# A change to a kernel

A Trainium2 kernel in raw Bass. Each change is traced through the code before it is run; then its result is given, and at the end why.

## The reference

~~~python
import numpy as np
import jax
import jax.numpy as jnp
def _softmax(x, axis=-1):
    return jax.nn.softmax(x, axis=axis)
def _gelu(x):
    return jax.nn.gelu(x, approximate=True)
def _silu(x):
    return jax.nn.silu(x)
def _sigmoid(x):
    return jax.nn.sigmoid(x)
def _layernorm(x, axis=-1, eps=1e-05):
    m = jnp.mean(x, axis=axis, keepdims=True)
    v = jnp.var(x, axis=axis, keepdims=True)
    return (x - m) / jnp.sqrt(v + eps)
def _scatter_add(tgt, idx, src, axis=0):
    return tgt.at[idx].add(src)
def _segment_sum(src, seg, n):
    return jax.ops.segment_sum(src, seg, n)
kernel_name = 'mk_rec_standalone_d1_rec_r8_bad525'
def setup_inputs(seed: int=0):
    np.random.seed(seed)
    _w = jnp.asarray
    def _rec_inputs():
        import jax
        import jax.numpy as jnp
        _rk = jax.random.key(seed)
        r_feat_emb = -0.000292821 + 1.00034 * jax.random.normal(jax.random.fold_in(_rk, 1), (2048, 32, 64), jnp.float32)
        return r_feat_emb
    r_feat_emb = _rec_inputs()
    def _L0_rec_setup():
        import jax, jax.numpy as jnp
        import numpy as np
        EMB_DIM = 64
        NUM_FIELDS = 32
        NUM_PAIRS = NUM_FIELDS * (NUM_FIELDS - 1) // 2
        D1 = 256
        BATCH = 256
        key = jax.random.key(seed)
        k1, k2, k3 = jax.random.split(key, 3)
        feat_emb = jax.random.normal(k1, (BATCH, NUM_FIELDS, EMB_DIM), dtype=jnp.float32)
        lim_k = float(np.sqrt(6.0 / (EMB_DIM + EMB_DIM)))
        kernel = jax.random.uniform(k2, (EMB_DIM, NUM_PAIRS, EMB_DIM), minval=-lim_k, maxval=lim_k, dtype=jnp.float32)
        lim_w = float(np.sqrt(6.0 / (NUM_PAIRS + D1)))
        W = jax.random.uniform(k3, (D1, NUM_PAIRS), minval=-lim_w, maxval=lim_w, dtype=jnp.float32)
        b = jnp.zeros((D1,), dtype=jnp.float32)
        return {'feat_emb': feat_emb, 'kernel': kernel, 'W': W, 'b': b}
    _L0_rec_all = _L0_rec_setup()
    _L0_rec_in = {k: v for k, v in _L0_rec_all.items() if k in ('kernel', 'W', 'b')}
    del _L0_rec_all
    return {'r_feat_emb': r_feat_emb, 'L0_rec_kernel': _L0_rec_in['kernel'], 'L0_rec_W': _L0_rec_in['W'], 'L0_rec_b': _L0_rec_in['b']}
def reference(r_feat_emb, L0_rec_kernel, L0_rec_W, L0_rec_b):
    import jax
    import jax.numpy as jnp
    def _L0_rec_ref(feat_emb, kernel, W, b):
        import jax, jax.numpy as jnp
        import numpy as np
        EMB_DIM = 64
        NUM_FIELDS = 32
        NUM_PAIRS = NUM_FIELDS * (NUM_FIELDS - 1) // 2
        D1 = 256
        BATCH = 256
        num_fields = feat_emb.shape[1]
        rows, cols = np.triu_indices(num_fields, k=1)
        p = feat_emb[:, rows, :]
        q = feat_emb[:, cols, :]
        pij = jnp.einsum('bpe,dpe,bpd->bp', p, kernel, q)
        return pij @ W.T + b
    y = _L0_rec_ref(r_feat_emb, L0_rec_kernel, L0_rec_W, L0_rec_b)
    return y
_drawn_inputs = setup_inputs
def setup_inputs(seed=0):
    import zlib
    import numpy as np
    out = dict(_drawn_inputs(seed))
    spreads = {'L0_rec_b': (0.0, 0.728)}
    factors = {}
    for name, (base, spread) in spreads.items():
        noise = np.random.default_rng([zlib.crc32(name.encode()), seed]).standard_normal(out[name].shape)
        drawn = base * np.exp(spread * noise) if base else spread * noise
        out[name] = jnp.asarray(drawn.astype(out[name].dtype))
    for name, factor in factors.items():
        out[name] = (out[name] * factor).astype(out[name].dtype)
    return out
~~~

## The kernel

This version passes the check below.

~~~python
from contextlib import ExitStack
import concourse.bass as bass
import numpy as np
from concourse import mybir
F32 = mybir.dt.float32
F32R = mybir.dt.float32r
ALU = mybir.AluOpType
ACT = mybir.ActivationFunctionType
BATCH, FIELDS, EMB, OUT = 2048, 32, 64, 256
PAIRS = FIELDS * (FIELDS - 1) // 2
COLS = 512
TILES = BATCH // COLS
QUADS = FIELDS // 4
MOVING_SLOTS = 12
TERM_RING = 3
PRODUCT_RING = 16
PAIR_RING = 4
GROUP = 4
WEIGHT_RING = 4
RAW_RING = 4
SUM_GROUP = 4
SUM_LAG = 3
UNFOLDED = (28,)
PER_BANK = 32
def plan_units():
    units = []
    def quads(v):
        for u in range(v):
            units.extend([("quad", u, 4 * v + t) for t in range(4)])
    quads(4)
    quads(3)
    units += [("ab", 4, None), ("ab", 3, None), ("cc", 4, 3), ("ab", 5, None)]
    quads(5)
    quads(2)
    units += [("ab", 2, None), ("cc", 5, 2), ("ab", 6, None), ("ab", 0, None)]
    quads(6)
    quads(1)
    units += [("ab", 1, None), ("cc", 6, 1), ("ab", 7, None), ("cc", 0, 7)]
    quads(7)
    return units
UNITS = plan_units()
N = len(UNITS)
GROUPS = N // GROUP
SUM_GROUPS = N // SUM_GROUP
BANKS = -(-N // PER_BANK)
MOVING_FIELDS = [(16, 8, 4), (17, 9, 5), (18, 10, 6), (19, 11, 7), (12, 24, 28), (13, 25), (14, 26),
                 (15, 27), (20, 2), (21, 1, 29), (22, 30), (23, 3, 31)]
PAIR_QUADS = [4, 3, 5, 2, 6, 0, 1, 7]
TERM_SLOT = [n % TERM_RING for n in range(N - 1)] + [(N - 3) % TERM_RING]
PRODUCT_SLOT = [n % PRODUCT_RING for n in range(N)]
WEIGHT_SLOT = [g % WEIGHT_RING for g in range(GROUPS)]
def free_after(slots, n):
    before = [m for m in range(len(slots)) if slots[m] == slots[n] and m < n]
    return before[-1] + 1 if before else max(m for m in range(len(slots)) if slots[m] == slots[n]) + 1 - len(slots)
def sums_after(n):
    if n % SUM_GROUP < SUM_GROUP - 1:
        return []
    g = n // SUM_GROUP
    if g < SUM_LAG:
        return {0: [SUM_GROUPS - 2], 1: [SUM_GROUPS - 1], 2: []}[g] if EARLY else [g - SUM_LAG + SUM_GROUPS]
    return [g - SUM_LAG, g - SUM_LAG + 1] if EARLY and g == SUM_GROUPS - 1 else [g - SUM_LAG]
EARLY = SUM_GROUPS * SUM_GROUP % PRODUCT_RING != 0
def chunk_fields(unit, c):
    kind, v, w = unit
    if kind == "quad":
        return (w,)
    if kind == "ab":
        return ((4 * v + 3,), (4 * v + 1, 4 * v + 3))[c]
    return (4 * (v, w)[c] + 2,)
def fields_of(unit):
    return chunk_fields(unit, 0) + chunk_fields(unit, 1)
FIRST_USE = {j: min(n for n in range(N) if j in fields_of(UNITS[n])) for j in range(1, FIELDS)}
LAST_USE = {j: max(n for n in range(N) if j in fields_of(UNITS[n])) for j in range(1, FIELDS)}
QUAD_USES = [[n for n in range(N) if UNITS[n][:2] == ("quad", u)] for u in range(QUADS - 1)]
PAIR_USES = [[n for n in range(N) if UNITS[n][0] != "quad" and v in UNITS[n][1:]] for v in PAIR_QUADS]
def pair_index(i, j):
    return i * (FIELDS - 1) - i * (i - 1) // 2 + j - i - 1
def unit_pairs(unit):
    kind, v, w = unit
    if kind == "quad":
        return [(4 * v + t, w) for t in range(4)]
    if kind == "ab":
        return [(4 * v, 4 * v + 3), (4 * v + 1, 4 * v + 3), (4 * v + 2, 4 * v + 3), (4 * v, 4 * v + 1)]
    return [(4 * q + t, 4 * q + 2) for q in (v, w) for t in range(2)]
def chunk_columns(unit, c):
    pairs = [pair_index(i, j) for i, j in unit_pairs(unit)]
    if unit[0] == "quad":
        return [(pair, 32 * c + e) for pair in pairs for e in range(32)]
    return [(pair, e) for pair in pairs[2 * c:2 * c + 2] for e in range(EMB)]
SEL_WIDTH = 60
def selectors():
    sel = np.zeros((128, 3, SEL_WIDTH), np.float32)
    for t in range(4):
        sel[32 * t:32 * t + 32, 0, 28 + t] = 1
    for t in range(2):
        sel[64 * t:64 * t + 64, 1, 28 + t] = 1
        sel[64 * t:64 * t + 64, 2, 30 + t] = 1
    return sel
def row_of(n):
    return n // PER_BANK, n % 4, 4 * (n % PER_BANK // 4)
def pair_slots():
    slots = np.full((BANKS, 128), -1)
    for n, unit in enumerate(UNITS):
        k, q, r = row_of(n)
        slots[k, 32 * q + r:32 * q + r + 4] = [pair_index(i, j) for i, j in unit_pairs(unit)]
    return slots
LOADS = sorted(range(FIELDS // 2), key=lambda p: min(FIRST_USE[j] for j in (2 * p, 2 * p + 1) if j))
MADE = [j for p in LOADS for j in (2 * p, 2 * p + 1) if j]
RANK = {j: n for n, j in enumerate(MADE)}
def fields_in(p):
    return [j for j in (2 * p, 2 * p + 1) if j]
def moving_slot(j):
    return next(s for s, fields in enumerate(MOVING_FIELDS) if j in fields)
def slot_free(j):
    fields = MOVING_FIELDS[moving_slot(j)]
    at = fields.index(j)
    return LAST_USE[fields[at - 1]] + 1 - (0 if at else N)
CUT = N - 16
LEAD = 12
SPACING = 2
DUE = {}
for j in reversed(MADE):
    needed = min(FIRST_USE[i] for i in fields_in(j // 2)) - LEAD
    DUE[j] = min([needed] + [DUE[i] - SPACING for i in MADE[RANK[j] + 1:RANK[j] + 2]])
for j in MADE:
    DUE[j] = max([slot_free(j), DUE[j], -LEAD] + [DUE[i] for i in MADE[:RANK[j]]])
def in_window(due):
    return (due, 0) if due < CUT else (due - N, 1)
QUAD_GROUPS = [g for g in range(SUM_GROUPS) if UNITS[SUM_GROUP * g][0] == "quad"]
FOLDED = [g for g in QUAD_GROUPS if g not in UNFOLDED]
FOLDED_FIRST = [g for g in FOLDED if g >= 25 or g % 2]
def low_by_vector(j):
    return j // 2 in (3, 7, 11, 13)
def split_by_vector(g):
    return g < 3 or g % 4 == 0
def bass_pair_interactions(nc, x, x_quads, x_pairs, k, wt, bias, sel, out):
    with ExitStack() as ctx:
        def sb(name, shape, dt=F32):
            return ctx.enter_context(nc.sbuf_tensor(name, shape, dt))
        def sem(name):
            return ctx.enter_context(nc.semaphore(name))
        weights = sb("weights", [128, WEIGHT_RING, GROUP * 256], F32R)
        raw_k = sb("raw_k", [128, RAW_RING, GROUP * 256])
        raw_x = sb("raw_x", [128, 2, 2, COLS])
        moving = sb("moving", [128, MOVING_SLOTS, 2, COLS], F32R)
        quad_x = sb("quad_x", [128, QUADS - 1, 2, COLS])
        pair_x = sb("pair_x", [128, PAIR_RING, 2, COLS])
        products = sb("products", [128, PRODUCT_RING, 2, COLS])
        pair_sums = sb("pair_sums", [128, BANKS, COLS])
        wt_sb = raw_k[:, RAW_RING - 1, :].rearrange("p (k o) -> p k o", k=BANKS)
        bias_sb = sb("bias_sb", [128, 2])
        sel_sb = sb("sel_sb", [128, 3, SEL_WIDTH])
        y_sb = sb("y_sb", [128, COLS])
        split_k = nc.dram_tensor("split_k", [GROUPS, 128, GROUP * 256], F32).ap()
        terms = [ctx.enter_context(nc.psum_tensor(f"terms{i}", [128, 2, COLS], F32)) for i in range(TERM_RING)]
        sums = ctx.enter_context(nc.psum_tensor("sums", [128, COLS], F32))
        y_ps = ctx.enter_context(nc.psum_tensor("y_ps", [128, COLS], F32))
        consts_landed = sem("consts_landed")
        w_landed = sem("w_landed")
        raw_k_landed = [sem(f"raw_k_landed{i}") for i in range(RAW_RING)]
        raw_x_landed = [sem(f"raw_x_landed{i}") for i in range(2)]
        weights_landed = [sem(f"weights_landed{i}") for i in range(WEIGHT_RING)]
        split_stored = [sem(f"split_stored{i}") for i in range(WEIGHT_RING)]
        quad_x_landed = [sem(f"quad_x_landed{i}") for i in range(QUADS - 1)]
        pair_x_landed = [sem(f"pair_x_landed{i}") for i in range(PAIR_RING)]
        weights_rounded = sem("weights_rounded")
        weights_split = sem("weights_split")
        weights_split_dve = sem("weights_split_dve")
        highs_ready = sem("highs_ready")
        lows_ready = sem("lows_ready")
        lows_ready_dve = sem("lows_ready_dve")
        terms_ready = sem("terms_ready")
        products_ready = sem("products_ready")
        folds_ready = sem("folds_ready")
        groups_summed = sem("groups_summed")
        sums_ready = sem("sums_ready")
        sums_saved = sem("sums_saved")
        y_ready = sem("y_ready")
        y_saved = sem("y_saved")
        y_stored = sem("y_stored")
        def wait(eng, s, tile, per_tile, more):
            if isinstance(tile, int):
                if per_tile * tile + more > 0:
                    eng.wait_ge(s, per_tile * tile + more)
            else:
                eng.wait_ge(s, tile * per_tile + more)
        def wait_split(eng, g):
            mine = sum(split_by_vector(f) == split_by_vector(g) for f in range(g + 1))
            eng.wait_ge(weights_split_dve if split_by_vector(g) else weights_split, mine)
        def wait_lows(eng, tile, fields):
            for s in (lows_ready, lows_ready_dve):
                mine = [j for j in MADE if low_by_vector(j) == (s is lows_ready_dve)]
                last = [mine.index(j) for j in fields if j in mine]
                if last:
                    wait(eng, s, tile, len(mine), max(last) + 1)
        def wait_folded(eng, tile, g):
            if isinstance(tile, int) and tile == 0:
                eng.wait_ge(folds_ready, FOLDED_FIRST.index(g) + 1)
            else:
                wait(eng, folds_ready, tile, len(FOLDED), len(FOLDED_FIRST) - len(FOLDED) + FOLDED.index(g) + 1)
        def each_tile(eng, one_tile):
            one_tile(0, True)
            with eng.Fori(1, TILES) as tile:
                one_tile(tile, False)
        def low_operands(j):
            at = moving_slot(j)
            return (moving[:, at, 1, :], raw_x[:, LOADS.index(j // 2) % 2, j % 2, :], moving[:, at, 0, :].bitcast(F32))
        block = ctx.enter_context(nc.Block())
        @block.sync
        def _(sp):
            def one_tile(tile, first):
                todo = []
                for g in range(GROUPS):
                    raw_due = {0: -N, 1: -9, 2: -8, 3: -7}.get(g, GROUP * (g - 5) + 2)
                    todo.append((raw_due if first else GROUP * free_after(WEIGHT_SLOT, g), 2, "k", g))
                for n, p in enumerate(LOADS):
                    if first and n < 2:
                        due = (-N + 1, -10)[n]
                    else:
                        due = max(DUE[max(1, 2 * p)] - 4, DUE[fields_in(LOADS[n - 2])[-1]] - (0 if n > 1 else N))
                    todo.append((due, 4, "x", n))
                for u in range(QUADS - 1):
                    todo.append((QUAD_USES[u][0] - 16 + 2 * u if first else QUAD_USES[u][-1] + 1 - N, 1, "quad", u))
                for a in range(QUADS):
                    todo.append((PAIR_USES[a][0] - 16, 1, "pair", a))
                for _, _, kind, a in sorted(todo):
                    if kind == "k" and first:
                        if a >= RAW_RING:
                            wait_split(sp, a - RAW_RING)
                        for h in range(2):
                            sp.dma_start(raw_k[64 * h:64 * h + 64, a % RAW_RING, :], k[a]).then_inc(raw_k_landed[a % RAW_RING], 16)
                    elif kind == "k":
                        sp.wait_ge(split_stored[a % WEIGHT_RING], 16 * WEIGHT_SLOT.count(a % WEIGHT_RING))
                        wait(sp, terms_ready, tile, N, GROUP * free_after(WEIGHT_SLOT, a))
                        sp.dma_start(weights[:, a % WEIGHT_RING, :].bitcast(F32), split_k[a]).then_inc(weights_landed[a % WEIGHT_RING], 16)
                    elif kind == "x":
                        at = (tile * FIELDS + 2 * LOADS[a]) * EMB * COLS
                        source = x[at:at + 2 * EMB * COLS] if first else x[bass.ds(sp.snap(at), 2 * EMB * COLS)]
                        if a > 1:
                            wait_lows(sp, tile, fields_in(LOADS[a - 2]))
                        else:
                            wait(sp, terms_ready, tile, N, max(FIRST_USE[j] for j in fields_in(LOADS[a - 2])) + 1 - N)
                        for h in range(2):
                            sp.dma_start(raw_x[64 * h:64 * h + 64, a % 2], source.rearrange("(f e b) -> e f b", f=2, b=COLS)
                                         ).then_inc(raw_x_landed[a % 2], 16)
                    elif kind == "quad":
                        wait(sp, products_ready, tile, N, QUAD_USES[a][-1] + 1 - N)
                        sp.dma_start(quad_x[:, a], x_quads[tile, a]).then_inc(quad_x_landed[a], 16)
                    else:
                        at = (tile * QUADS + PAIR_QUADS[a]) * 256 * COLS
                        source = x_pairs[at:at + 256 * COLS] if first else x_pairs[bass.ds(sp.snap(at), 256 * COLS)]
                        wait(sp, products_ready, tile, N, PAIR_USES[a - PAIR_RING][-1] + 1 - (0 if a >= PAIR_RING else N))
                        sp.dma_start(pair_x[:, a % PAIR_RING], source.rearrange("(p m b) -> p m b", m=2, b=COLS)
                                     ).then_inc(pair_x_landed[a % PAIR_RING], 16)
            def load_w():
                wait_split(sp, max(g for g in range(GROUPS) if g % RAW_RING == RAW_RING - 1))
                sp.dma_start(wt_sb, wt).then_inc(w_landed, 16)
            one_tile(0, True)
            load_w()
            with sp.Fori(1, TILES) as tile:
                one_tile(tile, False)
        @block.tensor
        def _(pe):
            def sum_group(tile, g, folded=True):
                if isinstance(tile, int) and tile == 0 and g == 0:
                    pe.wait_ge(consts_landed, 32)
                group = range(SUM_GROUP * g, SUM_GROUP * (g + 1))
                if SUM_GROUP * g % PER_BANK == 0:
                    wait(pe, sums_saved, tile, BANKS, SUM_GROUP * g // PER_BANK)
                if folded and g in (FOLDED_FIRST if isinstance(tile, int) and tile == 0 else FOLDED):
                    wait_folded(pe, tile, g)
                    chunks = [0]
                else:
                    wait(pe, products_ready, tile, N, SUM_GROUP * (g + 1))
                    chunks = [0, 1]
                for c in chunks:
                    for n in group:
                        _, q, r = row_of(n)
                        s = 0 if UNITS[n][0] == "quad" else 1 + c
                        last = pe.matmul(sums[32 * q:32 * q + 32, :], sel_sb[:, s, 28 - r:60 - r],
                                         products[:, PRODUCT_SLOT[n], c, :], start=c == 0 and n % PER_BANK < 4,
                                         stop=False, tile_position=(0, 32 * q), skip_group_check=True)
                last.then_inc(groups_summed, 1)
            def y_part(h, k, to):
                return pe.matmul(to, wt_sb[:, k, 128 * h:128 * h + 128], pair_sums[:, k, :], start=k == 0, stop=k == BANKS - 1)
            def one_tile(tile, first):
                for n, unit in enumerate(UNITS):
                    if n % GROUP == 0:
                        g = n // GROUP
                        if first:
                            wait_split(pe, g)
                        else:
                            per = WEIGHT_SLOT.count(g % WEIGHT_RING)
                            wait(pe, weights_landed[g % WEIGHT_RING], tile, 16 * per, 16 * (g // WEIGHT_RING + 1 - per))
                    new = [j for j in FIRST_USE if FIRST_USE[j] == n]
                    wait_lows(pe, tile, new)
                    wait(pe, products_ready, tile, N, free_after(TERM_SLOT, n))
                    for c in range(2):
                        at = 256 * (n % GROUP) + 128 * c
                        for j, rows in zip(chunk_fields(unit, c), (128, 64)):
                            for part in range(2):
                                mm = pe.matmul(terms[TERM_SLOT[n]][0:rows, c, :], weights[:, n // GROUP % WEIGHT_RING, at:at + rows],
                                               moving[:, moving_slot(j), part, :], start=part == 0, stop=part == 1)
                    mm.then_inc(terms_ready, 1)
                    for g in sums_after(n):
                        if g <= n // SUM_GROUP:
                            sum_group(tile, g)
                        elif not first:
                            sum_group(tile - 1, g)
                    if not first and n in Y_AT:
                        h, k = Y_AT[n]
                        if (h, k) == (0, 0):
                            wait(pe, sums_saved, tile, BANKS, 0)
                            pe.wait_ge(w_landed, 16)
                        if k == 0:
                            wait(pe, y_saved, tile, 2, h - 2)
                        mm = y_part(h, k, y_ps[:, :])
                        if k == BANKS - 1:
                            mm.then_inc(y_ready, 1)
            each_tile(pe, one_tile)
            sum_group(TILES - 1, SUM_GROUPS - 2)
            sum_group(TILES - 1, SUM_GROUPS - 1, folded=False)
            pe.wait_ge(y_saved, 2 * (TILES - 1))
            last_y = (y_ps[:, :], terms[0][:, 0, :])
            for k in range(BANKS):
                if k == BANKS - 1:
                    pe.wait_ge(sums_saved, BANKS * TILES)
                for h in range(2):
                    mm = y_part(h, k, last_y[h])
                    if k == BANKS - 1:
                        mm.then_inc(y_ready, 1)
        @block.vector
        def _(dve):
            def low_k(g):
                dve.wait_ge(weights_rounded, g + 1)
                w = weights[64:128, g % WEIGHT_RING, :]
                nc.vector.tensor_tensor(w, raw_k[64:128, g % RAW_RING, :], w.bitcast(F32), ALU.subtract).then_inc(weights_split_dve, 1)
            def one_tile(tile, first):
                for n, (kind, u, w) in enumerate(UNITS):
                    for j in MADE:
                        if low_by_vector(j) and DUE[j] + 2 == n:
                            wait(dve, highs_ready, tile, len(MADE), RANK[j] + 1)
                            nc.vector.tensor_tensor(*low_operands(j), ALU.subtract).then_inc(lows_ready_dve, 1)
                    for g in range(GROUPS):
                        if first and split_by_vector(g) and n == max(0, g, GROUP * (g - 3) + 2):
                            low_k(g)
                    if kind == "quad" and n == QUAD_USES[u][0]:
                        wait(dve, quad_x_landed[u], tile, 16, 16)
                    for a, v in enumerate(PAIR_QUADS):
                        if PAIR_USES[a][0] == n:
                            per = QUADS // PAIR_RING
                            wait(dve, pair_x_landed[a % PAIR_RING], tile, 16 * per, 16 * (a // PAIR_RING + 1))
                    wait(dve, groups_summed, tile, SUM_GROUPS, -(-free_after(PRODUCT_SLOT, n) // SUM_GROUP))
                    wait(dve, terms_ready, tile, N, n + 1)
                    if kind == "quad":
                        xi = quad_x[:, u]
                    elif kind == "ab":
                        xi = pair_x[:, PAIR_QUADS.index(u) % PAIR_RING]
                    else:
                        lo, hi = sorted(PAIR_QUADS.index(v) % PAIR_RING for v in (u, w))
                        xi = pair_x[:, lo:hi + 1:hi - lo, 0, :]
                    nc.vector.tensor_tensor(products[:, PRODUCT_SLOT[n]], terms[TERM_SLOT[n]][:, :, :], xi,
                                            ALU.mult).then_inc(products_ready, 1)
            each_tile(dve, one_tile)
        @block.gpsimd
        def _(pool):
            def low(tile, j):
                wait(pool, highs_ready, tile, len(MADE), RANK[j] + 1)
                nc.gpsimd.tensor_tensor(*low_operands(j), ALU.subtract).then_inc(lows_ready, 1)
            def low_k(g, lows, folds):
                wait(pool, lows_ready, 0, 0, lows)
                wait(pool, folds_ready, 0, 0, folds)
                pool.wait_ge(weights_rounded, g + 1)
                w = weights[64:128, g % WEIGHT_RING, :]
                nc.gpsimd.tensor_tensor(w, raw_k[64:128, g % RAW_RING, :], w.bitcast(F32), ALU.subtract).then_inc(weights_split, 1)
                wait_split(pool, g)
            def fold(tile, g):
                wait(pool, products_ready, tile, N, SUM_GROUP * (g + 1))
                at = PRODUCT_SLOT[SUM_GROUP * g]
                z = products[:, at:at + SUM_GROUP]
                nc.gpsimd.tensor_tensor(z[:, :, 0, :], z[:, :, 0, :], z[:, :, 1, :], ALU.add).then_inc(folds_ready, 1)
            def one_tile(tile, first):
                todo = [(*in_window(DUE[j]), "low", RANK[j]) for j in MADE if not low_by_vector(j)]
                todo += [(*in_window(SUM_GROUP * (g + 1) + 1), "fold", g) for g in (FOLDED_FIRST if first else FOLDED)]
                if first:
                    todo += [(GROUP * (g - 3) + 1, 0, "low_k", g) for g in range(GROUPS) if not split_by_vector(g)]
                lows = folds = 0
                for _, back, kind, a in sorted(todo):
                    if kind == "low_k":
                        low_k(a, lows, folds)
                    elif kind == "low":
                        low(tile, MADE[a])
                        lows += 1
                    elif not (first and back):
                        fold(tile - back, a)
                        folds += 1
            each_tile(pool, one_tile)
            for g in FOLDED:
                if in_window(SUM_GROUP * (g + 1) + 1)[1] and g < SUM_GROUPS - 1:
                    fold(TILES - 1, g)
        @block.scalar
        def _(act):
            def high(tile, j):
                at = LOADS.index(j // 2)
                per = len(LOADS) // 2
                wait(act, raw_x_landed[at % 2], tile, 32 * per, 32 * (at // 2 + 1))
                wait(act, terms_ready, tile, N, slot_free(j))
                nc.scalar.copy(moving[:, moving_slot(j), 0, :], raw_x[:, at % 2, j % 2, :]).then_inc(highs_ready, 1)
            def round_k(g):
                act.wait_ge(raw_k_landed[g % RAW_RING], 32 * (g // RAW_RING + 1))
                if g >= WEIGHT_RING:
                    act.wait_ge(terms_ready, GROUP * (g - WEIGHT_RING + 1))
                    act.wait_ge(split_stored[g % WEIGHT_RING], 16 * (g // WEIGHT_RING))
                nc.scalar.copy(weights[:, g % WEIGHT_RING, :], raw_k[:, g % RAW_RING, :]).then_inc(weights_rounded, 1)
            def save_sums(tile, k):
                wait(act, groups_summed, tile, SUM_GROUPS, min((k + 1) * PER_BANK // SUM_GROUP, SUM_GROUPS))
                nc.scalar.copy(pair_sums[:, k, :], sums[:, :]).then_inc(sums_saved, 1)
            def save_y(tile, h, source=y_ps[:, :], to=None):
                wait(act, y_ready, tile, 2, h + 1)
                if to is None:
                    to = y_sb[:, :]
                    wait(act, y_stored, tile, 32, 16 * h)
                nc.scalar.activation(to, source, ACT.Identity, bias=bias_sb[:, h:h + 1]).then_inc(y_saved, 1)
                wait(act, y_saved, tile, 2, h + 1)
                act.dma_start(out[h, tile], to).then_inc(y_stored, 16)
            def one_tile(tile, first):
                todo = [(*in_window(DUE[j] - 1), "high", RANK[j]) for j in MADE]
                todo += [(*in_window(min(PER_BANK * (k + 1) + SUM_GROUP * SUM_LAG - 1, N + SUM_GROUP * 2)), "sums", k) for k in range(BANKS)]
                todo += [(max(n for n in Y_AT if Y_AT[n][0] == h) + 1, 1, "y", h) for h in range(2)]
                if first:
                    todo += [(GROUP * (g - 3) if g else -N, 0, "round_k", g) for g in range(GROUPS)]
                    todo += [(GROUP * (g - 3) + (4 if split_by_vector(g) else 6), 0, "store_k", g) for g in range(GROUPS)]
                    todo += [(0, 0, "consts", a) for a in range(2)]
                for _, back, kind, a in sorted(todo):
                    if kind == "high":
                        high(tile, MADE[a])
                    elif kind == "round_k":
                        round_k(a)
                    elif kind == "store_k":
                        wait_split(act, a)
                        act.dma_start(split_k[a], weights[:, a % WEIGHT_RING, :].bitcast(F32)).then_inc(split_stored[a % WEIGHT_RING], 16)
                    elif kind == "consts":
                        chip, dram = ((sel_sb, sel), (bias_sb, bias))[a]
                        act.dma_start(chip[:], dram).then_inc(consts_landed, 16)
                    elif not (first and back):
                        (save_sums if kind == "sums" else save_y)(tile - back, a)
            each_tile(act, one_tile)
            save_sums(TILES - 1, BANKS - 1)
            save_y(TILES - 1, 0)
            save_y(TILES - 1, 1, terms[0][:, 0, :], products[:, 0, 0, :])
            act.wait_ge(y_stored, 32 * TILES)
Y_AT = {12: (0, 0), 17: (0, 1), 22: (0, 2), 29: (0, 3), 37: (1, 0), 53: (1, 1), 69: (1, 2), 85: (1, 3)}
def kernel(r_feat_emb, L0_rec_kernel, L0_rec_W, L0_rec_b):
    import concourse.bacc as bacc
    from concourse.bass_utils import run_bass_kernel_spmd
    x = np.ascontiguousarray(np.asarray(r_feat_emb).reshape(TILES, COLS, FIELDS, EMB).transpose(0, 2, 3, 1))
    x_quads = x.reshape(TILES, QUADS, 4, 2, 32, COLS)[:, :QUADS - 1].transpose(0, 1, 2, 4, 3, 5)
    x_quads = np.ascontiguousarray(x_quads.reshape(TILES, QUADS - 1, 128, 2, COLS))
    x_pairs = x.reshape(TILES, QUADS, 4, EMB, COLS)[:, :, [0, 2, 1, 0]].reshape(TILES, QUADS, 2, 2, EMB, COLS)
    x_pairs = np.ascontiguousarray(x_pairs.transpose(0, 1, 2, 4, 3, 5)).reshape(-1)
    cols = [col for unit in UNITS for c in range(2) for col in chunk_columns(unit, c)]
    k = np.asarray(L0_rec_kernel).reshape(EMB, PAIRS * EMB)[:, [pair * EMB + e for pair, e in cols]]
    k = np.ascontiguousarray(k.reshape(EMB, GROUPS, -1).transpose(1, 0, 2))
    slots = pair_slots().T
    w = np.asarray(L0_rec_W)
    wt = np.zeros((128, BANKS, OUT), w.dtype)
    wt[slots >= 0] = w.T[slots[slots >= 0]]
    bias = np.ascontiguousarray(np.asarray(L0_rec_b).reshape(2, 128).T)
    arrays = {"x": x.reshape(-1), "x_quads": x_quads, "x_pairs": x_pairs, "k": k, "wt": wt, "bias": bias, "sel": selectors()}
    nc = bacc.Bacc("TRN2", target_bir_lowering=False, num_devices=1)
    args = [nc.dram_tensor(f"in_{n}", a.shape, mybir.dt.from_np(a.dtype), kind="ExternalInput").ap()
            for n, a in arrays.items()]
    out = nc.dram_tensor("out_y", [2, TILES, 128, COLS], F32, kind="ExternalOutput").ap()
    bass_pair_interactions(nc, *args, out)
    r = run_bass_kernel_spmd(nc, [{f"in_{n}": a for n, a in arrays.items()}], core_ids=[0])
    y = np.asarray(r.results[0]["out_y"])
    return np.ascontiguousarray(y.transpose(1, 3, 0, 2).reshape(BATCH, OUT))
~~~

## The check

Each version is built for the chip and then run in the instruction-level simulator with its race detector on. The run must end, and the outputs must be finite and agree with the reference within bounds. A version can fail by a data race, a semaphore race, a deadlock, NaN or inf, wrong values, a read of memory that it has not written, or a refusal by the build. The simulator fills memory that was never written with NaN and refuses most reads of bytes that still belong to an earlier tile.

## Change 1, to the kernel above

~~~diff
--- before.py
+++ after.py
@@ -118,17 +118,21 @@
 CUT = N - 16
 LEAD = 12
 SPACING = 2
+FIRST_DELAY = 4
 DUE = {}
 for j in reversed(MADE):
     needed = min(FIRST_USE[i] for i in fields_in(j // 2)) - LEAD
     DUE[j] = min([needed] + [DUE[i] - SPACING for i in MADE[RANK[j] + 1:RANK[j] + 2]])
 for j in MADE:
     DUE[j] = max([slot_free(j), DUE[j], -LEAD] + [DUE[i] for i in MADE[:RANK[j]]])
+def due_of(j, first):
+    return DUE[j] + (FIRST_DELAY if first and 0 <= DUE[j] < 8 else 0)
 def in_window(due):
     return (due, 0) if due < CUT else (due - N, 1)
 QUAD_GROUPS = [g for g in range(SUM_GROUPS) if UNITS[SUM_GROUP * g][0] == "quad"]
 FOLDED = [g for g in QUAD_GROUPS if g not in UNFOLDED]
-FOLDED_FIRST = [g for g in FOLDED if g >= 25 or g % 2]
+MORE = (16, 22, 24)
+FOLDED_FIRST = [g for g in FOLDED if g >= 25 or g % 2 or g in MORE]
 def low_by_vector(j):
     return j // 2 in (3, 7, 11, 13)
 def split_by_vector(g):
@@ -338,7 +342,7 @@
             def one_tile(tile, first):
                 for n, (kind, u, w) in enumerate(UNITS):
                     for j in MADE:
-                        if low_by_vector(j) and DUE[j] + 2 == n:
+                        if low_by_vector(j) and due_of(j, first) + 2 == n:
                             wait(dve, highs_ready, tile, len(MADE), RANK[j] + 1)
                             nc.vector.tensor_tensor(*low_operands(j), ALU.subtract).then_inc(lows_ready_dve, 1)
                     for g in range(GROUPS):
@@ -380,7 +384,7 @@
                 z = products[:, at:at + SUM_GROUP]
                 nc.gpsimd.tensor_tensor(z[:, :, 0, :], z[:, :, 0, :], z[:, :, 1, :], ALU.add).then_inc(folds_ready, 1)
             def one_tile(tile, first):
-                todo = [(*in_window(DUE[j]), "low", RANK[j]) for j in MADE if not low_by_vector(j)]
+                todo = [(*in_window(due_of(j, first)), "low", RANK[j]) for j in MADE if not low_by_vector(j)]
                 todo += [(*in_window(SUM_GROUP * (g + 1) + 1), "fold", g) for g in (FOLDED_FIRST if first else FOLDED)]
                 if first:
                     todo += [(GROUP * (g - 3) + 1, 0, "low_k", g) for g in range(GROUPS) if not split_by_vector(g)]
@@ -424,7 +428,7 @@
                 wait(act, y_saved, tile, 2, h + 1)
                 act.dma_start(out[h, tile], to).then_inc(y_stored, 16)
             def one_tile(tile, first):
-                todo = [(*in_window(DUE[j] - 1), "high", RANK[j]) for j in MADE]
+                todo = [(*in_window(due_of(j, first) - 1), "high", RANK[j]) for j in MADE]
                 todo += [(*in_window(min(PER_BANK * (k + 1) + SUM_GROUP * SUM_LAG - 1, N + SUM_GROUP * 2)), "sums", k) for k in range(BANKS)]
                 todo += [(max(n for n in Y_AT if Y_AT[n][0] == h) + 1, 1, "y", h) for h in range(2)]
                 if first:
~~~

### Trace

1. The diff, in order.
 - Constants: `FIRST_DELAY = 4` and `due_of(j, first)` shift issue keys in tile 0 where `0 <= DUE[j] < 8`.
 - `MORE = (16, 22, 24)` enlarges `FOLDED_FIRST`: products, `folds_ready`, and the chunks PE sums into `sums`.
 - Vector: low trigger `due_of + 2 == n` (`moving`, `raw_x`, `lows_ready_dve`).
 - GpSimd: low keys (`lows_ready`).
 - Scalar: high keys (`highs_ready`).
 - No shape, allocation or DMA changes.

2. Which fields move? N=124. First uses are 16–19 at 0–3, 12–15 at 16–19, then 21 and 23 at 31. The backward pass gives DUE 12:0, 13:2, 14:4, 15:6, 20:13, 21:15, 22:17, 23:19; fields 16–19 are at -12, -12, -12, -10. `slot_free` is negative for 12–15, so the forward pass keeps those values. Four fields move, to 4, 6, 8, 10. Order against 20 at 13 is kept, so `RANK` still equals issue order.

3. Is any low lost or reordered on Vector? Vector owns 14 and 15: they fire at n=10 and n=12, and 22 at n=19. `mine.index(j)` in `wait_lows` stays 0, 1, 2. On GpSimd, 12 and 13 sit at 4 and 6, then 20 at 13. Scalar highs are at 3, 5, 7, 9, then 12. All counts match.

4. Does the later time miss a reader? PE reads field 12 at unit 16 behind `wait_lows(pe, tile, new)`, a semaphore wait, so lateness can only stall it. The loads into `raw_x` also wait: load 4 (key 9) on lows 12 and 13, load 5 (key 13) on lows 14 and 15. SP still orders by `DUE`, but the waits carry the safety.

5. Does the delay close a cycle? Vector n=12 needs high 15, Scalar key 9. Ahead of it are `round_k(5)` at 8, needing terms 8, `split_stored[1]` and raw load 5 (SP key 2, before the load at 9), and `store_k(4)` at 8, needing Vector `low_k(4)` at n=6. `store_k(3)` at 6 needs GpSimd `low_k(3)` at key 1, fed by `round_k(3)` at key 0. Vector reaches n=12 with weight groups 0–2 and quad loads 0–3 (SP keys up to 2); the quad-3 load precedes load 4. SP load 5 waits for Vector n=12, and nothing needed before that unit is queued behind it; raw load 7 is at key 10 and 8 at 14. High 12 needs raw load 2, SP key -4, which waits only on lows 16 and 17. No cycle.

6. GpSimd now runs `low_k(3)` (key 1) before low 12. Is its count stale? `low_k(a, lows, folds)` uses the counter of what was emitted: now 4 lows instead of 5. By `low_k(5)` at 9, lows=6 and folds=1 (fold 1 sorts first at key 9). The counts are reachable. `low_k(3)` touches `weights` and `raw_k`, and low 12 touches `moving` and `raw_x`; `low_k` ends with `wait_split(pool, g)`, so GpSimd has waited for that subtraction before it issues low 12.

7. New folds. FOLDED holds 27 groups (quad groups without 28). `FOLDED_FIRST` becomes 1,3,5,9,11,13,16,17,19,21,22,24,25,26,27,29,30: 17, sorted, and all members of FOLDED. Keys are 69, 93, 101, all below CUT=108, so they run in tile 0. Indices: 16 waits for 7, 22 for 11, 24 for 12, matching emission.

8. Does the count carry across tiles? Tile 1, g=0: 27 + (17-27) + 0 + 1 = 18, right after tile 0's 17. Groups 29 and 30 with `tile - 1` as a register value 0 take the general branch: -10+26+1 = 17 for group 30, and 16 for 29. Both agree with their positions, as the two lists share the suffix. Tile 0's folds 26, 27, 29, 30 are issued in tile 1's window, first because their keys are negative or small. Group 26 has key 109-124=-15, and 27 has -11.

 Correction: PE also sums 26 and 27 in tile 0, through `[g - SUM_LAG]`: group 26 after n=119, 27 after n=123. Key 109-124 with back=1 is skipped when `first`, and runs only in tile 1 as `fold(tile - 1, 26)`. PE waits 14 for it while GpSimd moves to tile 1's list; the first entries there have key -15, needing only products of tile 0. Low keys at -12 follow. Fold 27 at -11 comes after lows 16–18, whose highs wait for terms units of tile 0 at most 112 (`-12`); these are reachable. The change leaves this part alone.

9. Do the new folds stall or race? Fold 16 waits `products_ready` 68, fold 22 waits 92, fold 24 waits 100, each needing weight groups up to 16, 22, 24, whose splits have earlier keys. Vector rewrites slot 0 at n=80 after groups_summed 17; PE's group 16 waited for fold 7 first. Likewise n=104 waits 23 and n=112 waits 25. The in-place fold and its reads are thus ordered.

10. Values and banks: groups 16 and 24 open banks; `start=c == 0 and n % PER_BANK < 4` still holds with `chunks = [0]`, and `sums_saved` is waited before. Quads use selector 0 for both chunks, so one pass over chunk0+chunk1 gives the same sum. The operands are SBUF fp32, legal on GpSimd.

11. Nothing fails. The riskiest new access is fold 16 writing products in place, closed by `wait_folded` before the matmuls and by the Vector engine's `groups_summed` wait. The forecast is a pass.

Verdict before the run: it passes the check (chance of passing: 93 in 100).

### Result

The version passed the check.

## Why change 1 passed

A near version read memory that it had not written, or went out of bounds:

~~~text
RuntimeError: Attempt to read data for sbuf tensor moving (id: 9) accessed memory that's uninitialized
~~~

From that version to this one:

~~~diff
--- before.py
+++ after.py
@@ -118,5 +118,6 @@
 CUT = N - 16
 LEAD = 12
-SPACING=1.5
+SPACING = 2
+FIRST_DELAY = 4
 DUE = {}
 for j in reversed(MADE):
@@ -125,9 +126,12 @@
 for j in MADE:
     DUE[j] = max([slot_free(j), DUE[j], -LEAD] + [DUE[i] for i in MADE[:RANK[j]]])
+def due_of(j, first):
+    return DUE[j] + (FIRST_DELAY if first and 0 <= DUE[j] < 8 else 0)
 def in_window(due):
     return (due, 0) if due < CUT else (due - N, 1)
 QUAD_GROUPS = [g for g in range(SUM_GROUPS) if UNITS[SUM_GROUP * g][0] == "quad"]
 FOLDED = [g for g in QUAD_GROUPS if g not in UNFOLDED]
-FOLDED_FIRST = [g for g in FOLDED if g >= 25 or g % 2]
+MORE = (16, 22, 24)
+FOLDED_FIRST = [g for g in FOLDED if g >= 25 or g % 2 or g in MORE]
 def low_by_vector(j):
     return j // 2 in (3, 7, 11, 13)
@@ -339,5 +343,5 @@
                 for n, (kind, u, w) in enumerate(UNITS):
                     for j in MADE:
-                        if low_by_vector(j) and DUE[j] + 2 == n:
+                        if low_by_vector(j) and due_of(j, first) + 2 == n:
                             wait(dve, highs_ready, tile, len(MADE), RANK[j] + 1)
                             nc.vector.tensor_tensor(*low_operands(j), ALU.subtract).then_inc(lows_ready_dve, 1)
@@ -381,5 +385,5 @@
                 nc.gpsimd.tensor_tensor(z[:, :, 0, :], z[:, :, 0, :], z[:, :, 1, :], ALU.add).then_inc(folds_ready, 1)
             def one_tile(tile, first):
-                todo = [(*in_window(DUE[j]), "low", RANK[j]) for j in MADE if not low_by_vector(j)]
+                todo = [(*in_window(due_of(j, first)), "low", RANK[j]) for j in MADE if not low_by_vector(j)]
                 todo += [(*in_window(SUM_GROUP * (g + 1) + 1), "fold", g) for g in (FOLDED_FIRST if first else FOLDED)]
                 if first:
@@ -425,5 +429,5 @@
                 act.dma_start(out[h, tile], to).then_inc(y_stored, 16)
             def one_tile(tile, first):
-                todo = [(*in_window(DUE[j] - 1), "high", RANK[j]) for j in MADE]
+                todo = [(*in_window(due_of(j, first) - 1), "high", RANK[j]) for j in MADE]
                 todo += [(*in_window(min(PER_BANK * (k + 1) + SUM_GROUP * SUM_LAG - 1, N + SUM_GROUP * 2)), "sums", k) for k in range(BANKS)]
                 todo += [(max(n for n in Y_AT if Y_AT[n][0] == h) + 1, 1, "y", h) for h in range(2)]
~~~

The easiest place to break is the Vector engine's trigger, an equality with an integer unit number: `if low_by_vector(j) and due_of(j, first) + 2 == n`. A due time that matches no `n` drops the subtraction silently, while PE still waits by count. Here `SPACING = 2` and `FIRST_DELAY = 4` keep every due time whole. In tile 0, fields 14 and 15 move from 4 and 6 to 8 and 10, so they fire at n=10 and n=12, still in `MADE` order and before their first uses at 18 and 19.

The near version had `SPACING=1.5`. Recounted, field 14 falls due at 4.5, and fields 22, 27 and 6 at 17.5, 46.5 and 74.5; `DUE[j] + 2 == n` never holds for them. Field 15, due at 6, fires at n=8 and raises `lows_ready_dve` to 1, which is exactly what PE awaits for field 14 at unit 18. PE then reads `moving[:, 6, 1, :]`, never written. The message names `moving` but not the reader, so that pair is likely. GpSimd and Scalar sort their keys, so fractions drop nothing there.

The deciding rule comes from the code: a count short of the total proves which write landed only if every counted write is issued, in order.

On a chip. No chip run of this version is shown, and a pass in the simulator leaves that open.

The trace in hindsight. Step 3 decided it: it evaluated the Vector trigger at n=10, 12 and 19 and matched `mine.index(j)` to the increments. It did not say that the equality needs whole numbers.

Step 5, "quad loads 0–3 (SP keys up to 2)": the low at n=12 precedes that unit's quad wait, so only quad loads 0–2 are needed, with keys up to -4. Weight groups 0–2 are not enough either: Vector runs `low_k(4)` at n=6, which waits for `weights_rounded` 5 and so for raw load 4, at SP key -2. Step 8, "first because their keys are negative or small": only fold 26 comes first; fold 30, at key 1, follows lows 16–19 and 12. Step 8, "at most 112 (`-12`)": -12 is the issue key, while the wait uses `slot_free`; fields 16, 17 and 18 wait for 89, 93 and 94. None of these slips alters the conclusion.

The fold counts 7, 11, 12, 17 and 18 recount correctly. The simulator pass settles the cycle doubt of step 5 and the fold order of steps 8 and 9 for the simulator only.

To carry over. When a change shifts a schedule in which one engine emits work on `due + 2 == n` and its consumer waits by count, check that each shifted due time is a whole number inside the loop's range and keeps the counted order.
